# A change to a kernel

A Trainium2 kernel in Tile. Each change is traced through the code before it is run; then its result is given, and at the end why.

## The inputs

The reference program's inputs, by name, type and shape:

~~~text
L0_attn_x: float32 [4, 1024, 256]
L0_attn_wq: float32 [256, 256]
L0_attn_bq: float32 [256]
L0_attn_wk: float32 [256, 256]
L0_attn_bk: float32 [256]
L0_attn_wv: float32 [256, 256]
L0_attn_bv: float32 [256]
L0_attn_wo: float32 [256, 256]
L0_attn_bo: float32 [256]
L0_ffn_wqkv: float32 [2, 256, 1536]
L0_ffn_q_scale: float32 [2, 64]
L0_ffn_k_scale: float32 [2, 64]
L0_ffn_wo: float32 [2, 512, 256]
L0_ffn_ln_g: float32 [2, 256]
L0_ffn_ln_b: float32 [2, 256]
L0_ffn_w1: float32 [2, 256, 1364]
L0_ffn_b1: float32 [2, 1364]
L0_ffn_w2: float32 [2, 682, 256]
L0_ffn_b2: float32 [2, 256]
~~~

## The kernel

This version passes the check below. Parts that the changes do not touch are left out, as marked.

~~~python
from contextlib import ExitStack
import numpy as np
import concourse.bass as bass
import concourse.tile as tile
from concourse import mybir
from concourse._compat import with_exitstack
from concourse.masks import make_identity
F32 = mybir.dt.float32
AF = mybir.ActivationFunctionType
ALU = mybir.AluOpType
AX = mybir.AxisListType
PSUM = bass.MemoryType.PSUM
P = 128
B, T, D = 4, 1024, 256
NW = T // P
NT = B * NW
EPS = 1e-5
NEG = -1.0e30
H, HD, STRIP = 16, 16, 32
NC4 = H // 4
ONE = HD
VW = HD + 1
ASCALE = 0.25
DEPTH, LH, LD = 2, 8, 64
INNER = LH * LD
HID = 682
NF = 6
REST = HID - (NF - 1) * P
N1 = 2 * NF - 1
HALF = D // 2
GRP = 4
NCOL = 4 + DEPTH * (4 + N1)
# ... lines 33 to 50 left out
):
    nc = tc.nc
    const = ctx.enter_context(tc.tile_pool(name="const", bufs=1))
    y_sb = const.tile([P, NT, D], F32, name="y_sb")
    keep = ctx.enter_context(tc.tile_pool(name="keep", bufs=1, space=bass.MemoryType.DRAM))
    x_keep = keep.tile([B, P, NW, D], F32, name="x_keep")
    la = ctx.enter_context(tc.tile_pool(name="la", bufs=1))
    actx = ExitStack()
    xpool = actx.enter_context(tc.tile_pool(name="xpool", bufs=2))
    xs = {}
    def load_x(b, t0, t1):
        if t0 == 0:
            xs[b] = xpool.tile([P, NW, D], F32, tag="x", name=f"x_{b}")
        nc.sync.dma_start(
            xs[b][:, t0:t1, :], x[b, t0 * P : t1 * P, :].rearrange("(t p) d -> p t d", p=P),
        )
    load_x(0, 0, NW // 2)
    load_x(0, NW // 2, NW)
    layer = {}
    def load_attn(l):
        wqkv_sb = la.tile([P, 2, 3 * INNER], F32, tag="wqkv", name=f"wqkv_{l}")
        nc.sync.dma_start(wqkv_sb, wqkv[l].rearrange("(c p) n -> p c n", p=P))
        sc_sb = la.tile([P, 1, 4 * LD], F32, tag="sc", name=f"sc_{l}")
        nc.sync.dma_start(sc_sb, scales[l : l + 1].partition_broadcast(P))
        tab = (la if l == 0 else f1).tile([P, NW, 4 * LD], F32, tag="tab", name=f"tab_{l}")
        nc.sync.dma_start(tab, rope.rearrange("(w p) n -> p w n", p=P))
        layer[l] = dict(
            wqkv=wqkv_sb, sc=sc_sb, flat=tab,
            tab=tab.rearrange("p w (a s d) -> p w a s d", a=2, s=2),
        )
    def scale_tab(l):
        tab = layer[l]["flat"]
        nc.gpsimd.tensor_tensor(
            tab, tab, layer[l]["sc"].to_broadcast([P, NW, 4 * LD]), ALU.mult
        )
    def load_out(l):
        wlo_sb = la.tile([P, NC4, D], F32, tag="wlo", name=f"wlo_{l}")
        nc.sync.dma_start(wlo_sb, wlo[l].rearrange("(c p) n -> p c n", p=P))
        layer[l].update(wlo=wlo_sb)
    cols_sb = const.tile([P, NCOL], F32, name="cols_sb")
    rows_sb = const.tile([P, 2 + DEPTH, D], F32, name="rows_sb")
    ident = const.tile([P, P], F32, name="ident")
    make_identity(nc, ident)
    mhalf = const.tile([P, 16], F32, name="mhalf")
    nc.gpsimd.memset(mhalf, -0.5)
    zero = const.tile([P, 1], F32, name="zero")
    nc.gpsimd.memset(zero, 0.0)
    def masked(m, pattern, mult):
        nc.gpsimd.memset(m, 0.0)
        nc.gpsimd.affine_select(
            out=m, in_=m, compare_op=ALU.is_ge, fill=NEG, base=0, pattern=[[pattern, P]],
            channel_multiplier=mult,
        )
    mask_w = const.tile([P, 2 * P], F32, name="mask_w")
    masked(mask_w[:, 0:P], 1, -1)
    masked(mask_w[:, P : 2 * P], -1, 1)
    def rstd(pool, var, n, name):
        ve = pool.tile([P, NW], F32, tag="ve", name=f"ve_{name}")
        nc.vector.tensor_scalar_add(ve[:, 0:n], var, EPS)
        rs = pool.tile([P, NW], F32, tag="rs", name=f"rs_{name}")
        nc.gpsimd.tensor_tensor(rs[:, 0:n], ve[:, 0:n], mhalf[:, 0:n], ALU.pow)
        return rs
    with actx:
        aw = actx.enter_context(tc.tile_pool(name="aw", bufs=1))
        a1 = actx.enter_context(tc.tile_pool(name="a1", bufs=1))
        a2 = actx.enter_context(tc.tile_pool(name="a2", bufs=2))
        a3 = actx.enter_context(tc.tile_pool(name="a3", bufs=3))
        a5 = actx.enter_context(tc.tile_pool(name="a5", bufs=5))
        a8 = actx.enter_context(tc.tile_pool(name="a8", bufs=6))
        pat = actx.enter_context(tc.tile_pool(name="pat", bufs=3, space=PSUM))
        pas = actx.enter_context(tc.tile_pool(name="pas", bufs=3, space=PSUM))
        pa1 = actx.enter_context(tc.tile_pool(name="pa1", bufs=2, space=PSUM))
        def one(name):
            return pa1.tile([P, 512], F32, tag="one", name=name)
        mask_c = aw.tile([P, 512], F32, name="mask_c")
        nc.gpsimd.memset(mask_c, 0.0)
        masked(mask_c[:, 384:512], -1, 1)
        wq_sb = aw.tile([P, 2, D], F32, name="wq_sb")
        wk_sb = aw.tile([P, 2, D], F32, name="wk_sb")
        wv_sb = aw.tile([P, 2, D], F32, name="wv_sb")
        wo_sb = aw.tile([P, 2, D], F32, name="wo_sb")
        nc.sync.dma_start(wq_sb, wq.rearrange("(c p) n -> p c n", p=P))
        nc.sync.dma_start(wk_sb, wk.rearrange("(c p) n -> p c n", p=P))
        nc.sync.dma_start(cols_sb, cols)
        nc.sync.dma_start(wv_sb, wv.rearrange("(c p) n -> p c n", p=P))
        nc.sync.dma_start(rows_sb, rows.partition_broadcast(P))
        nc.sync.dma_start(wo_sb, wo.rearrange("(c p) n -> p c n", p=P))
        v_sb = []
        for i in range(2):
            v_sb.append(aw.tile([P, NW, H * VW + HD], F32, name=f"v_sb{i}"))
        qbuf = [aw.tile([P, T], F32, name=f"qbuf{i}") for i in range(3)]
        kbuf = [aw.tile([P, T], F32, name=f"kbuf{i}") for i in range(4)]
        nmax = []
        for i in range(NW):
            m = aw.tile([P, 4, STRIP], F32, name=f"nmax{i}")
# ... lines 146 to 160 left out
        NCH = B * NC4
        UNITS_T = [(0, kt) for kt in range(4)] + [(1, kt) for kt in range(8)]
        UNITS_M = (
# ... lines 164 to 166 left out
        NU = 12
        WARM = 26
        LAG = 2
        stats, xnTs, qTms, dense, avs_, mxs = {}, {}, {}, {}, {}, {}
        qTs, kTs = (lambda n: qbuf[n % 3]), (lambda n: kbuf[n % 4])
        def norm(b, t0=0, t1=NW):
            if t0 == 0:
                xnTs[b] = a1.tile([P, 2, T], F32, tag="xnT", name=f"xnT_{b}")
            mv = a5.tile([P, NW, 2], F32, tag="mv", name=f"mv_{b}_{t0}")
            for t in range(t0, t1):
                st = a2.tile([P, 6], F32, tag="st", name=f"st_{b}_{t}")
                nc.vector.bn_stats(st, xs[b][:, t, :])
                nc.vector.bn_aggr(mv[:, t, :], st)
            rs = rstd(a5, mv[:, t0:t1, 1], t1 - t0, f"a{b}_{t0}")
            for t in range(t0, t1):
                stats[b, "t", t] = (mv[:, t, 0:1], rs[:, t - t0 : t - t0 + 1])
        def prep_x(b, t2):
            for t in (2 * t2, 2 * t2 + 1):
                xn = a3.tile([P, D], F32, tag="xn", name=f"xn_{b}_{t}")
                mean, rs = stats.pop((b, "t", t))
                nc.vector.tensor_scalar(xn, xs[b][:, t, :], mean, rs, ALU.subtract, ALU.mult)
                stats[b, "xn", t] = xn
        def prep_a(b, t2):
            pt = one(f"pxn_{b}_{t2}")
            for i in range(2):
                xn = stats.pop((b, "xn", 2 * t2 + i))
                for c in range(2):
                    o = c * 256 + i * P
                    nc.tensor.transpose(pt[:, o : o + P], xn[:, c * P : (c + 1) * P], ident)
            nc.scalar.copy(
                xnTs[b][:, :, t2 * 256 : (t2 + 1) * 256], pt.rearrange("p (c n) -> p c n", c=2)
            )
        def prep_b(b, t2):
# ... lines 200 to 207 left out
            for i in range(2):
                nc.vector.tensor_tensor(
# ... lines 210 to 213 left out
                    rows_sb[:, 0, :].rearrange("p (h d) -> p h d", h=H),
                    ALU.add,
                )
            xb = xs[b][:, 2 * t2 : 2 * t2 + 2, :]
            nc.gpsimd.tensor_tensor(
                xb, xb, rows_sb[:, 1:2, :].to_broadcast([P, 2, D]), ALU.add
            )
        def project(b, d, which, h):
            if h == 0:
                dense[b, d, which] = a1.tile(
                    [P, T], F32, tag=f"dense{which}", name=f"dense{which}_{b}_{d}"
                )
            dst, wt = dense[b, d, which], (wq_sb, wk_sb)[which]
            pp = one(f"pp_{b}_{d}_{which}_{h}")
            ts = slice(h * 256, (h + 1) * 256)
            for k in range(2):
                nc.tensor.matmul(
                    pp[:, 0:256], lhsT=wt[:, k, d * P : (d + 1) * P], rhs=xnTs[b][:, k, ts],
                    start=(k == 0), stop=(k == 1),
                )
            nc.scalar.activation(
                dst[:, ts], pp[:, 0:256], AF.Identity,
                bias=cols_sb[:, which * 2 + d : which * 2 + d + 1],
            )
        def spread(n, h, kq=nc.sync):
            b, c = divmod(n, NC4)
            ts = slice(h * 512, (h + 1) * 512)
            for which, dst in enumerate((qTs(n), kTs(n))):
                for j in range(4):
                    r = (c % 2) * 64 + j * HD
                    (kq if which else nc.sync).dma_start(
                        dst[STRIP * j : STRIP * j + HD, ts],
                        dense[b, c // 2, which][r : r + HD, ts],
                    )
        def pair(n, u, pr):
# ... lines 249 to 253 left out
            def bank(pool, h):
                p, tag = ((pat, "t"), (pas, "s"))[pool]
                return p.tile([P, 512], F32, tag=tag, name=f"{'ts'[pool]}_{n}_{u}_{h}")
# ... lines 257 to 278 left out
            if sh:
                if i >= 4 and piece == 0 and pr == 0:
                    mxs[n + 1, i] = a5.tile([P, 4, 2], F32, tag="mx", name=f"mx_{n + 1}_{i}")
                for h in sh:
# ... lines 283 to 286 left out
                    if diag:
                        junk = a2.tile([P, 512], F32, tag="junk", name=f"junk_{n}_{u}_{h}")
# ... lines 289 to 298 left out
            for h in th:
                if h % 2 == 0:
                    et = a8.tile([P, 2, 512], F32, tag="et", name=f"et_{n}_{u}_{h}")
# ... lines 302 to 313 left out
        def put_maxima(n, qb):
            if qb == 0:
                qTms[n] = a2.tile([P, T], F32, tag="qTm", name=f"qTm_{n}")
            pm = one(f"pm_{n}_{qb}")
            for i in range(4):
                nc.tensor.transpose(
                    pm[:, i * P : (i + 1) * P],
                    nmax[4 * qb + i].rearrange("p j s -> p (j s)"), ident,
                )
            qs = slice(qb * 512, (qb + 1) * 512)
            nc.vector.tensor_tensor(qTms[n][:, qs], qTs(n)[:, qs], pm, ALU.subtract)
        def products(n, u):
# ... lines 326 to 338 left out
            if kt == 4 * qb + 3:
                avs = a2.tile([P, 512], F32, tag="avs", name=f"avs_{n}_{qb}")
                nc.scalar.copy(avs, av)
                avs_[n, "out", qb] = avs
        def put_out(n, qb):
# ... lines 344 to 349 left out
            rec = a2.tile([P, 4, 4, 1], F32, tag="rec", name=f"rec_{n}_{qb}")
# ... lines 351 to 359 left out
        def out_a(b, t2):
            pt = one(f"pot_{b}_{t2}")
            for i in range(2):
                for c in range(2):
                    o = (2 * i + c) * P
                    nc.tensor.transpose(
                        pt[:, o : o + P], y_sb[:, b * NW + 2 * t2 + i, c * P : (c + 1) * P], ident
                    )
            oTs[b, t2] = a2.tile([P, 2, 2, P], F32, tag="oT", name=f"oT_{b}_{t2}")
            nc.scalar.copy(oTs[b, t2].rearrange("p i c n -> p (i c n)"), pt)
        def out_b(b, t2):
# ... lines 371 to 381 left out
            mv = a2.tile([P, 2, 2], F32, tag="mvo", name=f"mvo_{b}_{t2}")
            for i in range(2):
                st = a2.tile([P, 6], F32, tag="sto", name=f"sto_{b}_{t2}_{i}")
# ... lines 385 to 388 left out
        def out_c(b, t2):
            mv, rs = stats.pop((b, t2))
            for i in range(2):
                t = 2 * t2 + i
                nc.vector.tensor_scalar(
                    y_sb[:, b * NW + t, :], xs[b][:, t, :], mv[:, i, 0:1], rs[:, i : i + 1],
                    ALU.subtract, ALU.mult,
                )
            if t2 == 3:
                nc.sync.dma_start(x_keep[b], xs.pop(b))
                if b + 2 < B:
                    load_x(b + 2, 0, NW)
        def fillers(n):
            b, c = divmod(n, NC4)
            f = [[] for _ in range(NU)]
            def put(u, fn, *a):
                f[u].append((fn, a))
            def spreads(u, h):
                put(u, spread, n + 2, h)
                put(u, spread, n + 3, h)
            def outs(ob, t2, u):
                put(u, out_a, ob, t2)
                put(u + 1, out_b, ob, t2)
                if u + 2 < NU:
                    put(u + 2, out_c, ob, t2)
            def quarters(pb, d, first, *slots):
                for i, u in enumerate(slots):
                    put(u, project, pb, d, (first + i) % 2, (first + i) // 2)
# ... lines 417 to 461 left out
        ):
# ... lines 463 to 483 left out
            for n in range(-1, NCH):
# ... lines 485 to 495 left out
                if n == 1:
                    load_attn(0)
                    load_out(0)
                if n == 3:
                    scale_tab(0)
# ... lines 501 to 517 left out
    lw = ctx.enter_context(tc.tile_pool(name="lw", bufs=1))
    f1 = ctx.enter_context(tc.tile_pool(name="f1", bufs=1))
    f2 = ctx.enter_context(tc.tile_pool(name="f2", bufs=2))
    f3 = ctx.enter_context(tc.tile_pool(name="f3", bufs=3))
    f4 = ctx.enter_context(tc.tile_pool(name="f4", bufs=4))
    f16 = ctx.enter_context(tc.tile_pool(name="f16", bufs=16))
    ps = ctx.enter_context(tc.tile_pool(name="ps", bufs=8, space=PSUM))
    def one(name):
        return ps.tile([P, 512], F32, tag="one", name=name)
    NG = NW // GRP
    groups = [
        (l, b, g) for l in range(DEPTH) for bp in range(0, B, 2) for g in range(NG)
        for b in (bp, bp + 1)
    ]
    wins = [(G, b, l, GRP * g + i) for G, (l, b, g) in enumerate(groups) for i in range(GRP)]
    N = len(wins)
    state, ffn, keys = {}, {}, {}
    def load_ffn(l):
        w1_sb = lw.tile([P, 2, N1 * P], F32, tag="w1", name=f"w1_{l}")
        nc.sync.dma_start(w1_sb, w1[l].rearrange("(c p) n -> p c n", p=P))
        c0 = 4 + l * (4 + N1)
        layer[l].update(
            w1=w1_sb, lg=cols_sb[:, c0 : c0 + 2], lb=cols_sb[:, c0 + 2 : c0 + 4],
            b1=cols_sb[:, c0 + 4 : c0 + 4 + N1],
        )
    def load_ffn2(l):
        w2_sb = lw.tile([P, NF, D], F32, tag="w2", name=f"w2_{l}")
        nc.sync.dma_start(w2_sb, w2[l].rearrange("(c p) n -> p c n", p=P))
        layer[l].update(w2=w2_sb)
    def ytile(n):
        _, b, _, w = wins[n]
        return b * NW + w
    def transposed(n):
        G, b, l, w = wins[n]
        t = ytile(n)
        pt = one(f"py_{n}")
        for c in range(2):
            nc.tensor.transpose(pt[:, c * P : (c + 1) * P], y_sb[:, t, c * P : (c + 1) * P], ident)
        hT = f2.tile([P, 2, P + 1], F32, tag="hT", name=f"hT_{n}")
        nc.scalar.copy(hT[:, :, 1 : P + 1], pt[:, 0:D].rearrange("p (c n) -> p c n", c=2))
        if w == 0:
            nc.scalar.copy(hT[:, 1, 0:1], zero)
        else:
            nc.scalar.copy(hT[:, 1, 0:1], state[b, "edge"])
        edge = f4.tile([P, 1], F32, tag="edge", name=f"edge_{n}")
        nc.scalar.copy(edge, hT[:, 1, P : P + 1])
        state[b, "edge"] = edge
        state[n, "hT"] = hT
    def qkv(n):
        G, b, l, w = wins[n]
        hT = state.pop((n, "hT"))
        lhs = (hT[:, 0, 1 : P + 1], hT[:, 1, 0:P])
        wt, tab5 = layer[l]["wqkv"], layer[l]["tab"]
        pq = [one(f"p{x}_{n}") for x in "qkv"]
        for i in range(3):
            for c in range(2):
                nc.tensor.matmul(
                    pq[i], lhsT=lhs[c], rhs=wt[:, c, i * INNER : (i + 1) * INNER],
                    start=(c == 0), stop=(c == 1),
                )
        m2 = f1.tile([P, 2, INNER], F32, tag="m2", name=f"m2_{n}")
        rot = f2.tile([P, 2, INNER], F32, tag="rot", name=f"rot_{n}")
        m3 = f1.tile([P, 2, INNER], F32, tag="m3", name=f"m3_{n}")
        hd = LD // 2
        for a in range(2):
            nc.scalar.activation(m2[:, a, :], pq[a], AF.Square)
            q3 = pq[a].rearrange("p (h d) -> p h d", h=LH)
            nc.vector.tensor_tensor(
                rot[:, a, :].rearrange("p (h d) -> p h d", h=LH), q3,
                tab5[:, w, a, 0:1, :].to_broadcast([P, LH, LD]), ALU.mult,
            )
            m33 = m3[:, a, :].rearrange("p (h d) -> p h d", h=LH)
            for lo, hi in ((0, hd), (hd, 0)):
                nc.vector.tensor_tensor(
                    m33[:, :, lo : lo + hd], q3[:, :, hi : hi + hd],
                    tab5[:, w, a, 1:2, lo : lo + hd].to_broadcast([P, LH, hd]), ALU.mult,
                )
        last = w % GRP == GRP - 1
        vt = (f2 if last else f4).tile(
            [P, INNER], F32, tag="vtl" if last else "vt", name=f"vt_{n}"
        )
        nc.scalar.copy(vt, pq[2])
        state[n, "vt"] = vt
        ss = f2.tile([P, 2 * LH], F32, tag="ss", name=f"ss_{n}")
        nc.vector.tensor_reduce(
            ss, m2.rearrange("p a (h d) -> p (a h) d", d=LD), AX.X, ALU.add
        )
        nc.vector.tensor_scalar_max(ss, ss, 1e-24)
        nc.gpsimd.tensor_tensor(rot, rot, m3, ALU.add)
        rn = f2.tile([P, 2 * LH, 1], F32, tag="rn", name=f"rn_{n}")
        nc.gpsimd.tensor_tensor(rn[:, :, 0], ss, mhalf, ALU.pow)
        rot3 = rot.rearrange("p a (h d) -> p (a h) d", d=LD)
        nc.gpsimd.tensor_tensor(rot3, rot3, rn.to_broadcast([P, 2 * LH, LD]), ALU.mult)
        state[n, "rot"] = rot
    def turn(n):
        G, b, l, w = wins[n]
        rot = state.pop((n, "rot"))
        qT = f2.tile([P, 4, P], F32, tag="lqT", name=f"lqT_{n}")
        if (b, l) not in keys:
            keys[b, l] = f1.tile(
                [P, 4, (GRP + 1) * P], F32, tag=f"keys{b % 2}", name=f"keys{l}_{b}"
            )
        kr, i0 = keys[b, l], w % GRP
        for a in range(2):
            pt = one(f"pt{a}_{n}")
            for i in range(4):
                nc.tensor.transpose(
                    pt[:, i * P : (i + 1) * P], rot[:, a, i * P : (i + 1) * P], ident
                )
            p3 = pt.rearrange("p (c n) -> p c n", c=4)
            if a == 0:
                nc.scalar.copy(qT, p3)
            else:
                nc.vector.tensor_copy(kr[:, :, (i0 + 1) * P : (i0 + 2) * P], p3)
                if i0 == GRP - 1 and w + 1 < NW:
                    nc.scalar.copy(kr[:, :, 0:P], p3)
        own = state.pop((n, "vt"))
        state[n, "qT"] = qT
        state[n, "blocks"] = ([] if w == 0 else [(0, state[b, "kv"])]) + [(1, own)]
        state[b, "kv"] = own
    def scores(n, g):
        G, b, l, w = wins[n]
        qT, kr = state[n, "qT"], keys[b, l]
        lo = P if w == 0 else 0
        k0 = (w % GRP) * P
        if g == 0:
            for k in ("mx", "nmx", "sum", "rsum"):
                state[n, k] = f2.tile([P, LH], F32, tag=f"l{k}", name=f"l{k}_{n}")
        mx, nmx, sums = (state[n, k] for k in ("mx", "nmx", "sum"))
        s = [one(f"ls_{n}_{g}_{par}") for par in range(2)]
        for ch in range(2):
            o = ch * 256
            for par in range(2):
                r = slice(64 * par, 64 * par + 64)
                nc.tensor.matmul(
                    s[par][:, o + lo : o + 256], lhsT=qT[r, 2 * g + ch, :],
                    rhs=kr[r, 2 * g + ch, k0 + lo : k0 + 256], start=True, stop=True,
                )
        es = []
        for ch in range(2):
            for par in range(2):
                h = 4 * g + 2 * ch + par
                e = f16.tile([P, 2 * P], F32, tag="e", name=f"e_{n}_{h}")
                nc.vector.tensor_tensor_reduce(
                    out=e[:, lo:], in0=s[par][:, ch * 256 + lo : (ch + 1) * 256],
                    in1=mask_w[:, lo:], scale=1.0, scalar=-3.0e38, op0=ALU.add,
                    op1=ALU.max, accum_out=mx[:, h : h + 1],
                )
                es.append(e)
        hs = slice(4 * g, 4 * g + 4)
        nc.vector.tensor_scalar_mul(nmx[:, hs], mx[:, hs], -1.0)
        for i, e in enumerate(es):
            h = 4 * g + i
            nc.scalar.activation(
                e[:, lo:], e[:, lo:], AF.Exp, bias=nmx[:, h : h + 1], accum_out=sums[:, h : h + 1]
            )
        state[n, "e", g] = es
    def scale_e(n, g):
        lo = P if wins[n][3] == 0 else 0
        sums, rsum = state[n, "sum"], state[n, "rsum"]
        hs = slice(4 * g, 4 * g + 4)
        nc.vector.reciprocal(rsum[:, hs], sums[:, hs])
        for i, e in enumerate(state[n, "e", g]):
            h = 4 * g + i
            nc.gpsimd.tensor_scalar(
                e[:, lo:], e[:, lo:], rsum[:, h : h + 1], 1.0, ALU.mult, ALU.mult
            )
    def turn_e(n, c):
        G, b, l, w = wins[n]
        lo = P if w == 0 else 0
        es = state[n, "e", c // 2][2 * (c % 2) : 2 * (c % 2) + 2]
        pe = one(f"pe_{n}_{c}")
        for par in range(2):
            for blk, _ in state[n, "blocks"]:
                o = par * 256 + blk * P
                nc.tensor.transpose(pe[:, o : o + P], es[par][:, blk * P : (blk + 1) * P], ident)
        eT = f4.tile([P, 2, 2 * P], F32, tag="eT", name=f"eT_{n}_{c}")
        src = pe.rearrange("p (a n) -> p a n", a=2)[:, :, lo:]
        if c % 2:
            nc.scalar.copy(eT[:, :, lo:], src)
        else:
            nc.vector.tensor_copy(eT[:, :, lo:], src)
        state[n, "eT", c] = eT
    def weigh(n, c):
        blocks = state[n, "blocks"]
        if c == 0:
            state[n, "po"] = one(f"plo_{n}")
        po, eT = state[n, "po"], state.pop((n, "eT", c))
        for i, (blk, v_) in enumerate(blocks):
            for par in range(2):
                h = 2 * c + par
                nc.tensor.matmul(
                    po[64 * par : 64 * par + 64, c * P : (c + 1) * P],
                    lhsT=v_[:, h * LD : (h + 1) * LD], rhs=eT[:, par, blk * P : (blk + 1) * P],
                    start=(i == 0), stop=(i == len(blocks) - 1), skip_group_check=True,
                )
        if c == 3:
            oT = f2.tile([P, 4, P], F32, tag="loT", name=f"loT_{n}")
            nc.scalar.copy(oT.rearrange("p c n -> p (c n)"), po)
            state[n, "oT"] = oT
    def attend(n):
        G, b, l, w = wins[n]
        oT, wt = state.pop((n, "oT")), layer[l]["wlo"]
        pw = one(f"pw_{n}")
        for c in range(4):
            nc.tensor.matmul(
                pw[:, 0:D], lhsT=oT[:, c, :], rhs=wt[:, c, :], start=(c == 0), stop=(c == 3)
            )
        t = ytile(n)
        nc.vector.tensor_tensor(y_sb[:, t, :], pw[:, 0:D], y_sb[:, t, :], ALU.add)
        for k in [k for k in state if k[0] == n]:
            if k[1] not in ("edge", "kv") or len(k) > 2:
                del state[k]
        if w % GRP < GRP - 1:
            return
        t0 = t - GRP + 1
        if w < GRP:
            hs = f4.tile([P, GRP, HALF], F32, tag="hs", name=f"hs_{G}")
            nc.gpsimd.memset(hs[0:1, 0, :], 0.0)
        else:
            hs = ffn.pop((l, b, "hs"))
        for r0, r1 in ((0, 112), (112, P - 1)):
            nc.sync.dma_start(hs[r0 + 1 : r1 + 1], y_sb[r0:r1, t0 : t0 + GRP, HALF:D])
        nc.sync.dma_start(hs[0:1, 1:GRP], y_sb[P - 1 : P, t0 : t0 + GRP - 1, HALF:D])
        ffn[G, "hs"] = hs
        if w + 1 < NW:
            nxt = f4.tile([P, GRP, HALF], F32, tag="hs", name=f"hsn_{G}")
            nc.sync.dma_start(nxt[0:1, 0, :], y_sb[P - 1 : P, t, HALF:D])
            ffn[l, b, "hs"] = nxt
        if l == DEPTH - 1:
            xr = f1.tile([P, GRP, D], F32, tag="xr", name=f"xr_{G}")
            nc.sync.dma_start(xr, x_keep[b, :, t0 - b * NW : t0 - b * NW + GRP, :])
            ffn[G, "xr"] = xr
    def f_norm(G):
        l, b, g = groups[G]
        t0 = b * NW + GRP * g
        hs = ffn[G, "hs"]
        mv = f2.tile([P, GRP, 2], F32, tag="fmv", name=f"fmv_{G}")
        for i in range(GRP):
            st = f3.tile([P, 2, 6], F32, tag="fst", name=f"fst_{G}_{i}")
            nc.vector.bn_stats(st[:, 0, :], y_sb[:, t0 + i, 0:HALF])
            nc.vector.bn_stats(st[:, 1, :], hs[:, i, :])
            nc.vector.bn_aggr(mv[:, i, :], st.rearrange("p a n -> p (a n)"))
        ffn[G, "mv"] = (mv, rstd(f2, mv[:, :, 1], GRP, f"f{G}"))
    def f_hn(G):
# ... lines 763 to 766 left out
        for i in range(GRP):
            hn = f4.tile([P, D], F32, tag="hn", name=f"hn_{G}_{i}")
# ... lines 769 to 774 left out
        yg = y_sb[:, t0 : t0 + GRP, :]
        nc.gpsimd.tensor_tensor(
            yg, yg, rows_sb[:, 2 + l : 3 + l, :].to_broadcast([P, GRP, D]), ALU.add
# ... lines 778 to 780 left out
    def f_turn(G):
# ... lines 782 to 789 left out
        hnT = f1.tile([P, 2, GRP * P], F32, tag="hnT", name=f"hnT_{G}")
# ... lines 791 to 796 left out
        act = f1.tile([P, NF, GRP * P], F32, tag="act", name=f"act_{G}")
        nc.gpsimd.memset(act[64:P, NF - 1, :], 0.0)
        ffn[G, "act"] = act
    def f_up(G, f):
        l, b, g = groups[G]
        hnT, act, wt, b1 = ffn[G, "hnT"], ffn[G, "act"], layer[l]["w1"], layer[l]["b1"]
        pg = {}
        rest = f == NF - 1
        for half, ff in ((1, NF - 1 + f), (0, f))[: 1 if rest else 2]:
# ... lines 806 to 811 left out
        ge = f2.tile([P, GRP * P], F32, tag="ge", name=f"ge_{G}_{f}")
# ... lines 813 to 826 left out
        act, wt = ffn[G, "act"], layer[l]["w2"]
# ... lines 828 to 842 left out
    F_PLAN = {
# ... lines 844 to 847 left out
    F_LAG = 2
    F_END = max(F_PLAN)
    def feed(n, place):
        q = 3 * (n - (GRP + F_LAG)) + place
        for G in range(max(0, (q - F_END) // (3 * GRP)), min(len(groups) - 1, q // (3 * GRP)) + 1):
            i = q - 3 * GRP * G
            for fn, *a in F_PLAN.get(i, []):
                fn(G, *a)
            if G == len(groups) // DEPTH - 1:
                if i == 14:
                    load_ffn(1)
                if i == 17:
                    load_ffn2(1)
    with tc.manual_schedule(
        engines={
            mybir.EngineType.PE, mybir.EngineType.Activation, mybir.EngineType.DVE,
            mybir.EngineType.Pool,
        }
    ):
        load_ffn(0)
        load_ffn2(0)
        transposed(0)
        half = N // DEPTH
        for n in range(N + F_LAG + F_END // 3 + 1):
            if n < N:
                qkv(n)
                if n == half - 1:
                    load_attn(1)
                    scale_tab(1)
            if 0 <= n - 3 < N:
                attend(n - 3)
                if n - 3 == half - 1:
                    load_out(1)
            a, e = n - 1, n - 2
            has_a, has_e = 0 <= a < N, 0 <= e < N
            if has_a:
                turn(a)
            if has_e:
                for c in range(4):
                    turn_e(e, c)
            if n + 1 < N:
                transposed(n + 1)
            feed(n, 0)
            if has_a:
                scores(a, 0)
                scores(a, 1)
            if has_e:
                for c in range(4):
                    weigh(e, c)
            feed(n, 1)
            if has_a:
                scale_e(a, 0)
                scale_e(a, 1)
            feed(n, 2)
def rope_table():
    f = np.float32
    half = np.arange(0, LD, 2, dtype=f)
    inv = f(1.0) / np.power(f(10000.0), half / f(LD))
    t = np.arange(T, dtype=f)
    fr = t[:, None] * inv[None, :]
    fr = np.concatenate([fr, fr], -1)
    base = (half + f(0.4 * LD)) / f(1.4 * LD)
    power = (t - f(T // 2)) / f(64.0)
    scale = np.power(base[None, :], power[:, None])
    scale = np.concatenate([scale, scale], -1)
    cos, sin = np.cos(fr), np.sin(fr)
    sin = np.concatenate([-sin[:, : LD // 2], sin[:, LD // 2 :]], -1)
    parts = [cos * scale * f(8.0), sin * scale * f(8.0), cos / scale, sin / scale]
    return np.concatenate(parts, -1).astype(f)
def kernel(**inputs):
# ... lines 918 to 921 left out
    def hidden(w):
        w = w.reshape(*w.shape[:-1], 2, HID)
        full = w[..., : HID - REST]
        rest = np.concatenate([w[..., HID - REST :], np.zeros((*w.shape[:-1], P // 2 - REST), f)], -1)
        flat = lambda v: v.reshape(*v.shape[:-2], -1)
        return np.concatenate([flat(full), flat(rest)], -1)
    def columns(v):
        return v.reshape(-1, P).T
# ... lines 930 to 951 left out
    nc = bacc.Bacc("TRN2", target_bir_lowering=False, num_devices=1)
    args = [
        nc.dram_tensor(k, a.shape, mybir.dt.from_np(a.dtype), kind="ExternalInput").ap()
        for k, a in arrays.items()
    ]
    args.append(nc.dram_tensor("out_0_dram", (B, T, D), F32, kind="ExternalOutput").ap())
# ... lines 958 to 962 left out
~~~

## The check

Each version is built for the chip and then run in the instruction-level simulator with its race detector on. The run must end, and the outputs must be finite and agree with the reference within bounds. A version can fail by a data race, a semaphore race, a deadlock, NaN or inf, wrong values, a read of memory that it has not written, or a refusal by the build. The simulator fills memory that was never written with NaN and refuses most reads of bytes that still belong to an earlier tile. Tile gives a tile its slot at its first write; tiles of one tag take their slots in the order in which the code first writes them, while other ready work may be reordered; a deadlock over slots is found when the kernel is built.

## Change 1, to the kernel above

~~~diff
--- before.py
+++ after.py
@@ -29,6 +29,8 @@
 N1 = 2 * NF - 1
 HALF = D // 2
 GRP = 4
+SEGQ, SEGK, NSEG = 2 * LH, 2 * LH + 4, 2 * LH + 8
+FAST = (4, 2)
 NCOL = 4 + DEPTH * (4 + N1)
 @with_exitstack
 def kernel_body(
@@ -70,18 +72,21 @@
     def load_attn(l):
         wqkv_sb = la.tile([P, 2, 3 * INNER], F32, tag="wqkv", name=f"wqkv_{l}")
         nc.sync.dma_start(wqkv_sb, wqkv[l].rearrange("(c p) n -> p c n", p=P))
-        sc_sb = la.tile([P, 1, 4 * LD], F32, tag="sc", name=f"sc_{l}")
-        nc.sync.dma_start(sc_sb, scales[l : l + 1].partition_broadcast(P))
-        tab = (la if l == 0 else f1).tile([P, NW, 4 * LD], F32, tag="tab", name=f"tab_{l}")
-        nc.sync.dma_start(tab, rope.rearrange("(w p) n -> p w n", p=P))
-        layer[l] = dict(
-            wqkv=wqkv_sb, sc=sc_sb, flat=tab,
-            tab=tab.rearrange("p w (a s d) -> p w a s d", a=2, s=2),
-        )
-    def scale_tab(l):
-        tab = layer[l]["flat"]
+        layer.setdefault(l, {}).update(wqkv=wqkv_sb)
+    def load_tab(l, i):
+        if i == 0:
+            sc_sb = la.tile([P, 1, 4 * LD], F32, tag="sc", name=f"sc_{l}")
+            nc.sync.dma_start(sc_sb, scales[l : l + 1].partition_broadcast(P))
+            layer.setdefault(l, {}).update(sc=sc_sb)
+        tab = la.tile([P, GRP, 4 * LD], F32, tag=f"tab{i}", name=f"tab{i}_{l}")
+        rows = rope[i * GRP * P : (i + 1) * GRP * P, :]
+        nc.sync.dma_start(tab, rows.rearrange("(w p) n -> p w n", p=P))
+        layer[l]["flat", i] = tab
+        layer[l]["tab", i] = tab.rearrange("p w (a s d) -> p w a s d", a=2, s=2)
+    def scale_tab(l, i):
+        tab = layer[l]["flat", i]
         nc.gpsimd.tensor_tensor(
-            tab, tab, layer[l]["sc"].to_broadcast([P, NW, 4 * LD]), ALU.mult
+            tab, tab, layer[l]["sc"].to_broadcast([P, GRP, 4 * LD]), ALU.mult
         )
     def load_out(l):
         wlo_sb = la.tile([P, NC4, D], F32, tag="wlo", name=f"wlo_{l}")
@@ -101,9 +106,10 @@
             out=m, in_=m, compare_op=ALU.is_ge, fill=NEG, base=0, pattern=[[pattern, P]],
             channel_multiplier=mult,
         )
-    mask_w = const.tile([P, 2 * P], F32, name="mask_w")
+    mask_w = const.tile([P, 3 * P], F32, name="mask_w")
     masked(mask_w[:, 0:P], 1, -1)
     masked(mask_w[:, P : 2 * P], -1, 1)
+    masked(mask_w[:, 2 * P :], 1, -1)
     def rstd(pool, var, n, name):
         ve = pool.tile([P, NW], F32, tag="ve", name=f"ve_{name}")
         nc.vector.tensor_scalar_add(ve[:, 0:n], var, EPS)
@@ -495,9 +501,12 @@
                     f[11] = [(project, (0, 1, 0, 0))]
                 if n == 1:
                     load_attn(0)
+                    load_tab(0, 0)
+                    load_tab(0, 1)
                     load_out(0)
                 if n == 3:
-                    scale_tab(0)
+                    scale_tab(0, 0)
+                    scale_tab(0, 1)
                 for u in range(NU):
                     pair(n, u, 0)
                     m, w = (n, u - LAG) if u >= LAG else (n - 1, u - LAG + NU)
@@ -520,7 +529,7 @@
     f2 = ctx.enter_context(tc.tile_pool(name="f2", bufs=2))
     f3 = ctx.enter_context(tc.tile_pool(name="f3", bufs=3))
     f4 = ctx.enter_context(tc.tile_pool(name="f4", bufs=4))
-    f16 = ctx.enter_context(tc.tile_pool(name="f16", bufs=16))
+    f5 = ctx.enter_context(tc.tile_pool(name="f5", bufs=5))
     ps = ctx.enter_context(tc.tile_pool(name="ps", bufs=8, space=PSUM))
     def one(name):
         return ps.tile([P, 512], F32, tag="one", name=name)
@@ -531,7 +540,14 @@
     ]
     wins = [(G, b, l, GRP * g + i) for G, (l, b, g) in enumerate(groups) for i in range(GRP)]
     N = len(wins)
-    state, ffn, keys = {}, {}, {}
+    state, ffn = {}, {}
+    ring_sb = f1.tile([P, 3 * NSEG * P + 2 * 4 * P], F32, name="ring_sb")
+    ring = ring_sb[:, 0 : 3 * NSEG * P].rearrange("p (s k n) -> p s k n", s=3, k=NSEG)
+    edges = ring_sb[:, 3 * NSEG * P :].rearrange("p (b k n) -> p b k n", b=2, k=4)
+    turned = f1.tile([P, NSEG, 4, 32], F32, name="turned")
+    nc.gpsimd.memset(turned, 0.0)
+    def fast(n):
+        return n < FAST[0] or n >= N - FAST[1]
     def load_ffn(l):
         w1_sb = lw.tile([P, 2, N1 * P], F32, tag="w1", name=f"w1_{l}")
         nc.sync.dma_start(w1_sb, w1[l].rearrange("(c p) n -> p c n", p=P))
@@ -567,7 +583,7 @@
         G, b, l, w = wins[n]
         hT = state.pop((n, "hT"))
         lhs = (hT[:, 0, 1 : P + 1], hT[:, 1, 0:P])
-        wt, tab5 = layer[l]["wqkv"], layer[l]["tab"]
+        wt, tab5 = layer[l]["wqkv"], layer[l]["tab", w // GRP]
         pq = [one(f"p{x}_{n}") for x in "qkv"]
         for i in range(3):
             for c in range(2):
@@ -584,131 +600,170 @@
             q3 = pq[a].rearrange("p (h d) -> p h d", h=LH)
             nc.vector.tensor_tensor(
                 rot[:, a, :].rearrange("p (h d) -> p h d", h=LH), q3,
-                tab5[:, w, a, 0:1, :].to_broadcast([P, LH, LD]), ALU.mult,
+                tab5[:, w % GRP, a, 0:1, :].to_broadcast([P, LH, LD]), ALU.mult,
             )
             m33 = m3[:, a, :].rearrange("p (h d) -> p h d", h=LH)
             for lo, hi in ((0, hd), (hd, 0)):
                 nc.vector.tensor_tensor(
                     m33[:, :, lo : lo + hd], q3[:, :, hi : hi + hd],
-                    tab5[:, w, a, 1:2, lo : lo + hd].to_broadcast([P, LH, hd]), ALU.mult,
+                    tab5[:, w % GRP, a, 1:2, lo : lo + hd].to_broadcast([P, LH, hd]), ALU.mult,
                 )
         last = w % GRP == GRP - 1
-        vt = (f2 if last else f4).tile(
+        vt = (f3 if last else f5).tile(
             [P, INNER], F32, tag="vtl" if last else "vt", name=f"vt_{n}"
         )
         nc.scalar.copy(vt, pq[2])
-        state[n, "vt"] = vt
+        state[n, "vt"], state[n, "rot"], state[n, "m"] = vt, rot, (m2, m3)
+    def rotate(n):
+        rot = state[n, "rot"]
+        m2, m3 = state.pop((n, "m"))
         ss = f2.tile([P, 2 * LH], F32, tag="ss", name=f"ss_{n}")
         nc.vector.tensor_reduce(
             ss, m2.rearrange("p a (h d) -> p (a h) d", d=LD), AX.X, ALU.add
         )
-        nc.vector.tensor_scalar_max(ss, ss, 1e-24)
         nc.gpsimd.tensor_tensor(rot, rot, m3, ALU.add)
         rn = f2.tile([P, 2 * LH, 1], F32, tag="rn", name=f"rn_{n}")
+        nc.gpsimd.tensor_scalar_max(ss, ss, 1e-24)
         nc.gpsimd.tensor_tensor(rn[:, :, 0], ss, mhalf, ALU.pow)
         rot3 = rot.rearrange("p a (h d) -> p (a h) d", d=LD)
         nc.gpsimd.tensor_tensor(rot3, rot3, rn.to_broadcast([P, 2 * LH, LD]), ALU.mult)
-        state[n, "rot"] = rot
+    def before(n):
+        G, b, l, w = wins[n]
+        if w % GRP == 0:
+            return edges[:, b % 2], True
+        return ring[:, n % 3, SEGK:NSEG], n % 3 == 2
+    def settle(n):
+        G, b, l, w = wins[n]
+        own = state.pop((n, "vt"))
+        if w == 0:
+            state[n, "blocks"] = [(1, own)]
+        else:
+            behind = before(n)[1]
+            state[n, "blocks"] = [(1 - behind, own), (int(behind), state[b, "kv"])]
+        state[b, "kv"] = own
+    def stage(n, e):
+        k0, k1 = NSEG, 0
+        if n is not None:
+            nc.vector.transpose(
+                turned[:, SEGQ:NSEG].rearrange("p k j r -> p (k j r)"),
+                state.pop((n, "rot")).rearrange("p a d -> p (a d)"),
+            )
+            settle(n)
+            k0, k1 = SEGQ, NSEG
+        if e is not None:
+            for g in range(2):
+                dst = turned[:, LH * g : LH * g + LH]
+                src = state.pop((e, "e", g))
+                if wins[e][3] == 0:
+                    dst = dst.rearrange("p (h b) j r -> p h b (j r)", b=2)[:, :, 1, :]
+                    src = src[:, :, P : 2 * P]
+                else:
+                    dst = dst.rearrange("p k j r -> p (k j r)")
+                    src = src.rearrange("p h k -> p (h k)")
+                nc.vector.transpose(dst, src)
+            k0, k1 = 0, max(k1, SEGQ)
+        if k1 == 0:
+            return
+        i = (n + 1 if n is not None else e) % 3
+        for a in range(4):
+            for j in range(4):
+                nc.sync.dma_start(
+                    ring[32 * j : 32 * j + 32, i, k0:k1, 32 * a : 32 * a + 32],
+                    turned[32 * a : 32 * a + 32, k0:k1, j, :],
+                )
     def turn(n):
-        G, b, l, w = wins[n]
         rot = state.pop((n, "rot"))
-        qT = f2.tile([P, 4, P], F32, tag="lqT", name=f"lqT_{n}")
-        if (b, l) not in keys:
-            keys[b, l] = f1.tile(
-                [P, 4, (GRP + 1) * P], F32, tag=f"keys{b % 2}", name=f"keys{l}_{b}"
-            )
-        kr, i0 = keys[b, l], w % GRP
-        for a in range(2):
+        for a, k in ((0, SEGQ), (1, SEGK)):
             pt = one(f"pt{a}_{n}")
             for i in range(4):
                 nc.tensor.transpose(
                     pt[:, i * P : (i + 1) * P], rot[:, a, i * P : (i + 1) * P], ident
                 )
-            p3 = pt.rearrange("p (c n) -> p c n", c=4)
-            if a == 0:
-                nc.scalar.copy(qT, p3)
-            else:
-                nc.vector.tensor_copy(kr[:, :, (i0 + 1) * P : (i0 + 2) * P], p3)
-                if i0 == GRP - 1 and w + 1 < NW:
-                    nc.scalar.copy(kr[:, :, 0:P], p3)
-        own = state.pop((n, "vt"))
-        state[n, "qT"] = qT
-        state[n, "blocks"] = ([] if w == 0 else [(0, state[b, "kv"])]) + [(1, own)]
-        state[b, "kv"] = own
+            copy = nc.vector.tensor_copy if a else nc.scalar.copy
+            copy(ring[:, (n + 1) % 3, k : k + 4], pt.rearrange("p (c n) -> p c n", c=4))
+        settle(n)
+    def keep_edge(n):
+        G, b, l, w = wins[n]
+        if w % GRP == GRP - 1 and w + 1 < NW:
+            nc.scalar.copy(edges[:, b % 2], ring[:, (n + 1) % 3, SEGK:NSEG])
     def scores(n, g):
         G, b, l, w = wins[n]
-        qT, kr = state[n, "qT"], keys[b, l]
-        lo = P if w == 0 else 0
-        k0 = (w % GRP) * P
+        mine = ring[:, (n + 1) % 3]
+        other, behind = before(n)
+        lo, m0 = (P if w == 0 else 0), (P if w and behind else 0)
         if g == 0:
             for k in ("mx", "nmx", "sum", "rsum"):
                 state[n, k] = f2.tile([P, LH], F32, tag=f"l{k}", name=f"l{k}_{n}")
         mx, nmx, sums = (state[n, k] for k in ("mx", "nmx", "sum"))
         s = [one(f"ls_{n}_{g}_{par}") for par in range(2)]
         for ch in range(2):
-            o = ch * 256
+            o, c = ch * 256, 2 * g + ch
             for par in range(2):
                 r = slice(64 * par, 64 * par + 64)
+                keys = mine[r, SEGK + c, :]
+                if w:
+                    first, second = (keys, other[r, c, :])[:: 1 if behind else -1]
+                    keys = bass.AP(
+                        first.tensor, first.offset,
+                        [first.ap[0], (second.offset - first.offset, 2), (1, P)],
+                    )
                 nc.tensor.matmul(
-                    s[par][:, o + lo : o + 256], lhsT=qT[r, 2 * g + ch, :],
-                    rhs=kr[r, 2 * g + ch, k0 + lo : k0 + 256], start=True, stop=True,
-                )
-        es = []
+                    s[par][:, o + lo : o + 256], lhsT=mine[r, SEGQ + c, :], rhs=keys,
+                    start=True, stop=True,
+                )
+        e = f3.tile([P, 4, 2 * P], F32, tag="e", name=f"e_{n}_{g}")
         for ch in range(2):
             for par in range(2):
-                h = 4 * g + 2 * ch + par
-                e = f16.tile([P, 2 * P], F32, tag="e", name=f"e_{n}_{h}")
+                i = 2 * ch + par
+                h = 4 * g + i
                 nc.vector.tensor_tensor_reduce(
-                    out=e[:, lo:], in0=s[par][:, ch * 256 + lo : (ch + 1) * 256],
-                    in1=mask_w[:, lo:], scale=1.0, scalar=-3.0e38, op0=ALU.add,
+                    out=e[:, i, lo:], in0=s[par][:, ch * 256 + lo : (ch + 1) * 256],
+                    in1=mask_w[:, m0 + lo : m0 + 2 * P], scale=1.0, scalar=-3.0e38, op0=ALU.add,
                     op1=ALU.max, accum_out=mx[:, h : h + 1],
                 )
-                es.append(e)
         hs = slice(4 * g, 4 * g + 4)
         nc.vector.tensor_scalar_mul(nmx[:, hs], mx[:, hs], -1.0)
-        for i, e in enumerate(es):
+        for i in range(4):
             h = 4 * g + i
             nc.scalar.activation(
-                e[:, lo:], e[:, lo:], AF.Exp, bias=nmx[:, h : h + 1], accum_out=sums[:, h : h + 1]
-            )
-        state[n, "e", g] = es
+                e[:, i, lo:], e[:, i, lo:], AF.Exp, bias=nmx[:, h : h + 1],
+                accum_out=sums[:, h : h + 1],
+            )
+        state[n, "e", g] = e
     def scale_e(n, g):
         lo = P if wins[n][3] == 0 else 0
-        sums, rsum = state[n, "sum"], state[n, "rsum"]
+        sums, rsum, e = state[n, "sum"], state[n, "rsum"], state[n, "e", g]
         hs = slice(4 * g, 4 * g + 4)
         nc.vector.reciprocal(rsum[:, hs], sums[:, hs])
-        for i, e in enumerate(state[n, "e", g]):
+        for i in range(4):
             h = 4 * g + i
             nc.gpsimd.tensor_scalar(
-                e[:, lo:], e[:, lo:], rsum[:, h : h + 1], 1.0, ALU.mult, ALU.mult
+                e[:, i, lo:], e[:, i, lo:], rsum[:, h : h + 1], 1.0, ALU.mult, ALU.mult
             )
     def turn_e(n, c):
-        G, b, l, w = wins[n]
-        lo = P if w == 0 else 0
-        es = state[n, "e", c // 2][2 * (c % 2) : 2 * (c % 2) + 2]
+        lo = P if wins[n][3] == 0 else 0
+        e = state[n, "e", c // 2]
         pe = one(f"pe_{n}_{c}")
         for par in range(2):
             for blk, _ in state[n, "blocks"]:
                 o = par * 256 + blk * P
-                nc.tensor.transpose(pe[:, o : o + P], es[par][:, blk * P : (blk + 1) * P], ident)
-        eT = f4.tile([P, 2, 2 * P], F32, tag="eT", name=f"eT_{n}_{c}")
-        src = pe.rearrange("p (a n) -> p a n", a=2)[:, :, lo:]
-        if c % 2:
-            nc.scalar.copy(eT[:, :, lo:], src)
-        else:
-            nc.vector.tensor_copy(eT[:, :, lo:], src)
-        state[n, "eT", c] = eT
+                nc.tensor.transpose(
+                    pe[:, o : o + P], e[:, 2 * (c % 2) + par, blk * P : (blk + 1) * P], ident
+                )
+        dst = ring[:, n % 3, 4 * c : 4 * c + 4].rearrange("p (a b) n -> p a (b n)", a=2)[:, :, lo:]
+        copy = nc.scalar.copy if c % 2 else nc.vector.tensor_copy
+        copy(dst, pe.rearrange("p (a n) -> p a n", a=2)[:, :, lo:])
     def weigh(n, c):
         blocks = state[n, "blocks"]
         if c == 0:
             state[n, "po"] = one(f"plo_{n}")
-        po, eT = state[n, "po"], state.pop((n, "eT", c))
+        po, eT = state[n, "po"], ring[:, n % 3]
         for i, (blk, v_) in enumerate(blocks):
             for par in range(2):
                 h = 2 * c + par
                 nc.tensor.matmul(
                     po[64 * par : 64 * par + 64, c * P : (c + 1) * P],
-                    lhsT=v_[:, h * LD : (h + 1) * LD], rhs=eT[:, par, blk * P : (blk + 1) * P],
+                    lhsT=v_[:, h * LD : (h + 1) * LD], rhs=eT[:, 2 * h + blk, :],
                     start=(i == 0), stop=(i == len(blocks) - 1), skip_group_check=True,
                 )
         if c == 3:
@@ -845,12 +900,14 @@
         9: [(f_up, 2)], 10: [(f_up, 3)], 11: [(f_up, 4)], 12: [(f_up, 5)], 14: [(f_down, 0)],
         15: [(f_down, 1)], 16: [(f_down, 2)], 17: [(f_down, 3)],
     }
-    F_LAG = 2
+    F_LAG = 4
     F_END = max(F_PLAN)
+    def f_start(G):
+        sooner = 6 if G == 0 else 3 if G == len(groups) - 1 else 0
+        return 3 * (GRP * G + GRP + F_LAG) - sooner
     def feed(n, place):
-        q = 3 * (n - (GRP + F_LAG)) + place
-        for G in range(max(0, (q - F_END) // (3 * GRP)), min(len(groups) - 1, q // (3 * GRP)) + 1):
-            i = q - 3 * GRP * G
+        for G in range(len(groups)):
+            i = 3 * n + place - f_start(G)
             for fn, *a in F_PLAN.get(i, []):
                 fn(G, *a)
             if G == len(groups) // DEPTH - 1:
@@ -861,43 +918,52 @@
     with tc.manual_schedule(
         engines={
             mybir.EngineType.PE, mybir.EngineType.Activation, mybir.EngineType.DVE,
-            mybir.EngineType.Pool,
+            mybir.EngineType.Pool, mybir.EngineType.SP,
         }
     ):
         load_ffn(0)
         load_ffn2(0)
         transposed(0)
         half = N // DEPTH
-        for n in range(N + F_LAG + F_END // 3 + 1):
+        def at(n, late, soon):
+            return [w for w in range(N) if w + (soon if fast(w) else late) == n]
+        for n in range(f_start(len(groups) - 1) // 3 + F_END // 3 + 2):
+            for w in at(n, 5, 3):
+                attend(w)
+                if w == half - 1:
+                    load_out(1)
             if n < N:
                 qkv(n)
                 if n == half - 1:
                     load_attn(1)
-                    scale_tab(1)
-            if 0 <= n - 3 < N:
-                attend(n - 3)
-                if n - 3 == half - 1:
-                    load_out(1)
-            a, e = n - 1, n - 2
-            has_a, has_e = 0 <= a < N, 0 <= e < N
-            if has_a:
-                turn(a)
-            if has_e:
+            r, m = ((w if 0 <= w < N and not fast(w) else None) for w in (n - 1, n - 3))
+            stage(r, m)
+            for w in at(n, 10 * N, 1):
+                turn(w)
+            if n < N:
+                rotate(n)
+            for w in at(n, 10 * N, 2):
                 for c in range(4):
-                    turn_e(e, c)
+                    turn_e(w, c)
             if n + 1 < N:
                 transposed(n + 1)
+            if n in (half - 8, half):
+                load_tab(1, n // half)
             feed(n, 0)
-            if has_a:
-                scores(a, 0)
-                scores(a, 1)
-            if has_e:
+            now = at(n, 2, 1)
+            for w in now:
+                scores(w, 0)
+                scores(w, 1)
+                keep_edge(w)
+            for w in at(n, 4, 2):
                 for c in range(4):
-                    weigh(e, c)
+                    weigh(w, c)
+            if n in (half - 7, half + 1):
+                scale_tab(1, n // half)
             feed(n, 1)
-            if has_a:
-                scale_e(a, 0)
-                scale_e(a, 1)
+            for w in now:
+                scale_e(w, 0)
+                scale_e(w, 1)
             feed(n, 2)
 def rope_table():
     f = np.float32
@@ -949,7 +1015,7 @@
         "w2": np.concatenate([w2, np.zeros((DEPTH, NF * P - HID, D), f)], 1),
     }
     arrays = {f"in_{k}_dram": np.ascontiguousarray(v) for k, v in arrays.items()}
-    nc = bacc.Bacc("TRN2", target_bir_lowering=False, num_devices=1)
+    nc = bacc.Bacc("TRN2", target_bir_lowering=False, num_devices=1, dynamic_dma_scratch_size=1024)
     args = [
         nc.dram_tensor(k, a.shape, mybir.dt.from_np(a.dtype), kind="ExternalInput").ap()
         for k, a in arrays.items()
~~~

### Trace

1. Hunks in order.
- Constants: `SEGQ, SEGK, NSEG` = 16, 20, 24 and `FAST = (4, 2)`.
- `load_attn` loses the rope table. `load_tab(l, i)` and `scale_tab(l, i)` use half tables, tags `tab0` and `tab1`, in `la`.
- `mask_w` grows to 3P columns.
- `f16` goes and `f5` comes. `ring_sb` (3 slots of 24 segments, plus `edges`) and `turned` come, and `keys` goes.
- `qkv` is split into `qkv` and `rotate`. `vt` moves to `f5` and `vtl` to `f3`.
- `before`, `settle`, `stage` (DVE 32x32 transposes plus 16 DMAs) and `keep_edge` are new.
- `scores` builds its keys operand by hand. `e` becomes one tile per half window, `f3` tag `e`, bufs 3.
- `turn_e` and `weigh` use the ring in place of `eT`.
- `F_LAG` becomes 4, with `f_start`. SP joins the manual engines and the loop is rewritten.
- The DMA scratch argument is set to 1024.

2. Trip counts. `groups` has 2·2·2·2 = 16 entries, so `N` = 64 and `half` = 32. `fast(n)` holds for 0..3 and for 62, 63.

3. Half tables. Is each loaded before use? Layer 0 is loaded at n == 1 and scaled at n == 3 of the first phase. Layer 1 uses `n in (half - 8, half)`, which gives i = 24 // 32 = 0 and 32 // 32 = 1. Windows 24..31 are groups 6 and 7, with g = 1, so they read `tab0` no longer. `tab1` is last read by `qkv(31)` and reloaded at 32. Its first layer 1 reader is window 40. `sc` is set when i == 0. These names are in place before their reads.

4. Block transposition. `turned[32a+r, k, j, c]` holds `in[32a+c, 128k+32j+r]`. The DMA puts partitions `32 * a` at `ring[32 * j..., k, 32 * a...]`, which is the full transpose. Sizes: 8·4·32 = 1024 for `rot`, and 4·256 = 1024 for `e`. VectorE transposes only 32x32 blocks by the Trainium skill's page "VectorE: DVE Perf Modes"; the DMAs supply the block move. When window w is 0, block 0 of `turned` is skipped, but `memset(turned, 0.0)` has defined it.

5. Ring slots. Late window n stores Q and K at iteration n+1 in slot (n+1)%3, and its weights at iteration n+3 in slot n%3. For n = 5, Q and K go to slot 0 at iteration 6. `scores(5)` at iteration 7 reads slots 0 and 2, slot 2 having been written at iteration 5 for window 4. `stage` next writes slot 2 at iteration 8. The weights of 5 go to slot 2 at iteration 8, `weigh(5)` reads at iteration 9, and the next write of that slot is at iteration 11. No overwrite comes too early.

6. Key operand. With n%3 == 2 the neighbour is in slot 2 and the own keys in slot 0, so `(keys, other)[::1]` puts the own keys first. `m0 = P` then selects the own mask followed by the previous mask, and `settle` gives own block 0. Otherwise the order is reversed and the step is still positive. `edges` lie after the ring, so `True` fits there. Both parts start on the same partition, so the offset difference is a free-axis step (6144 for slots 0 and 2), well inside a 16-bit field. The operand stays legal.

7. Edges. Window 3 saves to `edges[0]` at iteration 4, and window 8 (b = 0, w = 4) reads at iteration 10. `keep_edge(7)` serves window 12. The next writer of `edges[0]` is window 19, so nothing is lost.

8. Value tiles. The `vt` sequence is 0,1,2,4,5,6,8,9,10,12,13,14. Window 14 takes the slot of 8, whose last reader is `weigh(9)` at iteration 13. `vtl` 15 takes the slot of 3, last read by `weigh(8)` at iteration 12. Both release in time.

9. Middle trip for tag `e`. Each window takes two of the three slots at iteration n+2, and `stage` reads them at the start of iteration n+3. At iteration 12 `scores(10)` writes e10_0 and e10_1. At iteration 13 `stage(12, 10)` reads them, then `scores(11)` takes the free slot and the one just released. The steady state moves. Entry: `scores(3)` runs at iteration 4 and `scores(4)` at 6, and `turn_e(3)` reads at 5, so this also moves.

10. Last trips for tag `e`. At n = 63, `at(n, 2, 1)` yields 61 (61 + 2, late) and 62 (62 + 1, fast), so `now` is [61, 62]. Can four tiles be written in one iteration with three slots? The order is e60_0, e60_1, e61_0, e61_1, e62_0, e62_1. e62_0 needs the slot of e60_1, read by `stage(None, 60)` at the start of iteration 63; that is free. e62_1 needs the slot of e61_0.

11. Who last reads e61_0? `scale_e(61, 0)` is traced after all of `now`'s scores. Then at n = 64, r = 63 is fast and m = 61, so `stage(None, 61)` runs `src = state.pop((e, "e", g))` and `nc.vector.transpose(dst, src)`. That is on DVE in iteration 64. The write of e62_1 is `nc.vector.tensor_tensor_reduce(out=e[:, i, lo:], ...)`, on DVE in iteration 63.

12. Could the order change? DVE and Pool are both listed in `tc.manual_schedule`, so both keep the written order. The Trainium skill's PSUM page calls VectorE's queue strict FIFO. The write waits for the release of e61_0, and that release waits for a transpose behind the write on the same engine. No other slot of tag `e` is free: e61_1 is also last read at iteration 64, and e62_0 is read at iteration 64 by `turn_e(62)`. The wait closes on itself.

13. Remaining places. `lmx` and its kin have two slots: window 62 takes that of 60, last read in iteration 62. `loT` at the tail: `weigh(60)` and `weigh(62)` at iteration 64 are drained by `attend` at the top of 65. `attend(61)` precedes `attend(63)` at 66, and G = 15 starts at place 201, iteration 67. G = 14 and G = 15 are 9 places apart instead of 12 and share the one-slot `act`; `f_turn` and part of the plan are left out, so nothing is concluded there. The SBUF total cannot be formed from the printed lines.

14. Weighing. The ring, mask, table and transpose logic close. The tail fault in tag `e` holds on every schedule permitted by the manual engines and should be met when slots are assigned at build. The forecast is a deadlock over the `e` slots at iteration 63.

Verdict before the run: it deadlocks (chance of passing: 4 in 100).

### Result

The version deadlocked.

~~~text
DeadlockException: Deadlock detected!
Tile e_62_1_18713 (needed by I-18714, InstCustomDveAnt from kernel.py::719) is waiting for a slot of tag 'e' of pool 'f3' (bufs=3); all of that tag's slots are held by e_61_0_18661, e_61_1_18677, e_62_0_18697.
If the tiles on a line above must be live at the same time, raise bufs= for their tag or give some of them another tag.
  line 1024, in kernel: with tile.TileContext(nc) as tc:
~~~

## Trying a fix

Steps 10 to 12 found it: `e_62_1` needs a slot of `f3` while `e_61_0`, `e_61_1` and `e_62_0` hold all three. That one tile needs other storage; the 4 KiB `m2` slot is idle once `rotate(63)` has read it.

~~~diff
--- before.py
+++ after.py
@@ -712,5 +712,8 @@
                     start=True, stop=True,
                 )
-        e = f3.tile([P, 4, 2 * P], F32, tag="e", name=f"e_{n}_{g}")
+        spare = g == 1 and n == N - FAST[1]
+        e = (f1 if spare else f3).tile(
+            [P, 4, 2 * P], F32, tag="m2" if spare else "e", name=f"e_{n}_{g}"
+        )
         for ch in range(2):
             for par in range(2):
~~~

At iteration 63 DVE reads `m2_63` in `rotate(63)` before `scores(62, 1)` writes the borrowed slot, and no later `qkv` needs it. At 64 `stage(None, 61)` frees two `e` slots for window 63. No bytes are added; a fourth `e` slot would cost 4 KiB. Left open are the closer G = 14 and 15 on `act`, the SBUF total and races or values that the deadlock hid. Chance of passing: 66 in 100.

The patched version passed the check.

The run confirms that the tail now schedules and that the outputs and both race checks hold; the patched version was not run on a chip. The patch cures the fault: the fourth tile has real storage, and for its slot its write waits for uses of `m2_63` already ahead of it. It gives up a uniform rule for the tiles of `scores`, since the exception covers one half of window `N - FAST[1]`. No other printed place shows the same slip.

## Why change 1 failed

A tile waiting for a slot can be served only if, for at least one slot of its tag, the last use neither stands behind the waiting write on an engine kept in code order nor waits for work that does. The rule follows from the slot rules under "The check" and from `tc.manual_schedule`.

Before the change every window had the same delay, so one iteration ran `scores` for one window. That wrote eight tiles of tag `e` into sixteen slots, and `turn_e` read the previous window's eight earlier in the same iteration.

On a chip. The build stops while the instructions are being ordered, so no program exists and nothing reaches a chip.

The trace in hindsight. Steps 10 to 12 decided it and hold: two windows in `now`, four tiles on three slots, and the releasing reader behind the blocked write on DVE.

Step 13 left open the one-slot `act` under groups 14 and 15 starting 9 places apart, with `f_turn` left out. The patched version keeps that spacing and passes, as it does with the ring, mask and half-table logic of steps 3 to 7. The SBUF total left open there also fits, and the patch adds no bytes to it. No second fault showed.

To carry over. When a software pipeline gives some windows a shorter delay, count the tiles of each tag written in the iterations where late and fast windows meet, and compare with `bufs`. Check whether the use that frees a slot stands after the waiting write on a manually ordered engine, or waits, on whatever engine it runs, for an instruction that does.
